# A change to a kernel

A Trainium2 kernel in raw Bass. Each change is traced through the code before it is run; then its result is given, and at the end why.

## The inputs

From the reference program:

~~~python
kernel_name = 'mk_gnn_ffn_d1_gnn_r16_9a5b85'
~~~

The reference program's inputs, by name, type and shape:

~~~text
x: float32 [3125, 256]
src: int32 [103125]
dst: int32 [103125]
L0_gnn_W_in: float32 [256, 256]
L0_gnn_b_in: float32 [256]
L0_gnn_W_out: float32 [256, 256]
L0_gnn_b_out: float32 [256]
L0_ffn_gamma: float32 [256]
L0_ffn_beta: float32 [256]
L0_ffn_Wr: float32 [256, 8]
L0_ffn_br: float32 [8]
L0_ffn_W1: float32 [8, 256, 512]
L0_ffn_b1: float32 [8, 512]
L0_ffn_W2: float32 [8, 512, 256]
L0_ffn_b2: float32 [8, 256]
~~~

## The kernel

This version passes the check below. Parts that the changes do not touch are left out, as marked.

~~~python
from contextlib import ExitStack
import concourse.bass as bass
from concourse import mybir
F32 = mybir.dt.float32
F16 = mybir.dt.float16
I32 = mybir.dt.int32
I16 = mybir.dt.int16
ALU = mybir.AluOpType
ACT = mybir.ActivationFunctionType
AX = mybir.AxisListType
ROUND = 1.5 * 2.0**23
def gnn_ffn(nc, x, src, dst, edges, W_inT, b_in, W_outT, b_out, gamma, beta, Wr, br, W1, b1, W2, b2, out):
    N, D = x.shape
    E = src.shape[0]
    NP = 125
    T = N // NP
    DK = D // 128
    WIN = 5
    NR = T // WIN
    Q = WIN * T
    SL = 2
    SLOTS = SL * NP
# ... lines 23 to 25 left out
    STEPS = 6
    PAIRS = [(t, min(2, T - t)) for t in range(0, T, 2)]
# ... lines 28 to 30 left out
    EARLY = T - WIN
    EC = E // NP
    assert N < 2**15 and EC % GRAN == 0
    assert N == NP * T and E % (GRAN * NP) == 0 and (E - SLOTS) % GRAN == 0
    NE, _, H = W1.shape
# ... lines 36 to 42 stand in the diff
    FU = 8
    FR = 4
# ... lines 45 to 53 left out
    y_dram = nc.dram_tensor("y_dram", (TOP * N, D), F32, kind="Internal").ap()
    xs_v = xs_dram.rearrange("(p t) f -> p t f", t=T)
    y_v = y_dram.rearrange("(k p t) f -> k p t f", k=TOP, t=T)
    out_v = out.rearrange("(p t) f -> p t f", t=T)
# ... lines 58 to 65 stand in the diff
        def sb(name, shape, dt):
            return ctx.enter_context(nc.sbuf_tensor(name, shape, dt))
        def sem(name):
            return ctx.enter_context(nc.semaphore(name))
# ... lines 70 to 72 left out
        v_a = sb("v_a", [128, T * 2 * D], F16)
        v_b = sb("v_b", [128, T * 2 * D], F16)
        ps = ctx.enter_context(nc.psum_tensor("ps", [128, 8, 512], F32))
        def over(buf, at, n, dt, parts=128):
            size = 4 if dt in (F32, I32) else 2
            assert at % size == 0
            v = buf[0:parts, at // 2:at // 2 + n * size // 2]
            return v if dt == F16 else v.bitcast(dt)
        def of_tile(flat, i, u, at, n):
            dt, size = flat.dtype, 2 if flat.dtype == F16 else 4
            tiles = flat.bitcast(mybir.dt.uint8).rearrange("p (i u b) -> p i u b", i=T // WIN, u=WIN)
            group = bass.ds(i, 1) if not isinstance(i, int) else slice(i, i + 1)
            return tiles[:, group, u, at * size:(at + n) * size].rearrange("p a b -> p (a b)").bitcast(dt)
        adj_w = adj[0:NP, 0:ADJ].rearrange("b (r q p) -> b r q p", r=NR, q=Q)
        va = v_a[0:NP, :].rearrange("p (t f) -> p t f", t=T)
        vb = v_b[0:NP, :].rearrange("p (t f) -> p t f", t=T)
# ... lines 89 to 96 stand in the diff
        covered = sb("covered", [1, 1], I32)
        at = (T - WIN) * T * NP * 2
        x_flat = over(adj, at, T * D, F32, NP)
        x_all = x_flat.rearrange("p (t f) -> p t f", t=T)
        at = 0
# ... lines 102 to 109 left out
        at = (WIN * T * NP * 2 + 3) // 4 * 4
# ... lines 111 to 113 left out
        at = digits_at
# ... lines 115 to 121 left out
        at = end
# ... lines 123 to 155 left out
        at = 0
# ... lines 157 to 166 left out
        x1 = adj[0:NP, :].bitcast(F32).rearrange("p (t r) -> p t r", t=T)[:, :, 0:D]
        XW = 2 * D
        EW = DK * H
        assert EW == HK * D and XW + 2 * EW + 2 * D <= REG
        ex8 = adj[:, :].bitcast(mybir.dt.uint8).rearrange("p (t r) -> p t r", t=T)
# ... lines 172 to 186 stand in the diff
        def taker(buf):
            used = [0]
            def take(n, dt, parts=128):
                v = over(buf, used[0], n, dt, parts)
                used[0] += (n * (4 if dt in (F32, I32) else 2) + 3) // 4 * 4
                assert used[0] <= (T * REG * 2 if buf is adj else T * 2 * D * 2), used
                return v
            return take
        fa = taker(v_a)
# ... lines 196 to 202 stand in the diff
        stats2 = fa(6, F32, NP)
        mv_t = fa(2, F32, NP)
        mv2 = fa(2 * T, F32, NP).rearrange("p (t s) -> p t s", s=2)
        ve2, sd2, rt2 = (fa(WIN, F32, NP) for _ in range(3))
        rr = fa(T, F32, NP)
        gb_max = fa(2, F32)
        gb_sq = fa(2, F32)
        xn_sq = fa(2, F32)
# ... lines 211 to 222 stand in the diff
        p_plus1 = fa(1, F32)
        w_top1, w_top2 = fa(T, F32, NP), fa(T, F32, NP)
# ... lines 225 to 232 stand in the diff
        xs_r = [xs_f[0:NP, j * 2 * D:(j + 1) * 2 * D] for j in range(3)]
        fb = taker(v_b)
        oh_pos = fb(T * TOP * 128, F16, NP).rearrange("p (n x c) -> p n x c", x=128, c=CB)
        oh1, oh2, tmp1, tmp2, both, sum_a, sum_b, pos = (fb(T * NE, F32, NP).rearrange("p (t e) -> p t e", t=T) for _ in range(8))
# ... lines 237 to 267 left out
        k_inv = fe(STEPS, F32, NP)
        deg_e = fe(T, F32, NP)
        term_e = fe(T * D, F32, NP).rearrange("p (t f) -> p t f", t=T)
        h_e = fe(T * D, F32, NP).rearrange("p (t f) -> p t f", t=T)
# ... lines 272 to 279 stand in the diff
        h_in = [sem(f"h_in{r}") for r in range(2)]
        h_out = [sem(f"h_out{r}") for r in range(3)]
# ... lines 282 to 289 stand in the diff
        out_sem = sem("out_sem")
        e_gathered = [sem(f"e_gathered{r}") for r in range(EU)]
        block = ctx.enter_context(nc.Block())
        HALVES = (slice(0, 112), slice(112, NP))
        RB = [0, 1, 2, 0, 1]
        DIGITS_AT, KEYS_AT, FIRST_AT = 2, 3, 5
        PRIOR = [(2, 0), (2, 0), (1, 0), (2, 1), (2, 1)]
        LAST = (STEPS - 1) * T
        def ring(d, u):
            return RB[(u - d) % WIN]
        def uses(i, u, d):
            w = (u - d) % WIN
            group = i + (u - d - w) // WIN
            return PRIOR[w][0] * group + PRIOR[w][1]
        def need(eng, s, value):
            if not (isinstance(value, int) and value <= 0):
                eng.wait_ge(s, value)
        def loaded(table, most):
            def load(j, eng):
                _, values = nc.values_load_multi_w_load_instructions(
# ... lines 310 to 312 left out
            return load
        experts = loaded(exp_of, NE - 1)
# ... lines 315 to 320 stand in the diff
        def first_groups(n):
            end = T if n == NPAIR + 2 else min(T, 2 * (n - FIRST_AT) + 2)
            return range(max(0, 2 * (n - FIRST_AT)), end)
        def win_cells(slot):
            return ps[:, 2 * slot:2 * slot + 2, :].rearrange("b k c -> b (k c)")[:, 0:WIN * 128]
        def key_block(r, which):
            in_bank = 8 // SL
            at = r % in_bank * SL * 128
# ... lines 329 to 333 left out
        def loop(eng, first, end, body):
            if end - first == 1:
                body(first)
            else:
                with eng.Fori(first, end) as i:
                    body(i)
        def step_groups(eng, s, t0, t1, tiles):
            first, end = t0 // WIN, t1 // WIN
            if s > 0:
                loop(eng, first, NE // 2, lambda i: tiles(i, True))
                first = NE // 2
            loop(eng, first, end, lambda i: tiles(i, False))
# ... lines 346 to 365 left out
        def _(sp):
            dst_v = dst.rearrange("(p e) -> p e", p=NP)
            for part in HALVES:
                sp.dma_start(dst_i32[part, :], dst_v[part, :]).then_inc(S["dst_in"], 16)
            for n, (t, m) in enumerate(PAIRS):
                sp.wait_ge(S["h_act"], tiles_to(n + 1))
                for part in HALVES:
                    sp.dma_start(h_v[part, t:t + m, :], h_f[n % 3][part, 0:m * D].rearrange("p (t f) -> p t f", t=m)).then_inc(h_out[n % 3], 16)
# ... lines 374 to 379 stand in the diff
                        if u == 0:
                            sp.wait_ge(S["h_used"], n + 2)
                        elif u > 1:
# ... lines 383 to 397 stand in the diff
                if has(0):
                    if u == 0:
                        sp.wait_ge(S["h_used"], n + 2)
                    elif u > 1:
                        sp.wait_ge(S["h_used"], n + 1)
                    sp.dma_start(h_ring[0:NP, u % 2, :],
                                 h_v[:, bass.ds(n, 1), :].rearrange("p a f -> p (a f)")).then_inc(h_in[u % 2], 16)
                if has(2):
                    sp.wait_ge(S["v_ready"], T + n - 1)
                    sp.dma_start(early_v[:, bass.ds(n - 2, 1), :].rearrange("p a f -> p (a f)"),
                                 v_early[ring(2, u)]).then_inc(early_out[ring(2, u)], 16)
            early_step(sp, early)
            for r, per in enumerate((2, 2, 1)):
                sp.wait_ge(early_out[r], 16 * per * (EARLY // WIN))
            sp.wait_ge(S["win_ps"], NR * T + 2)
            for part in HALVES:
                sp.dma_start(vb[part, 0:EARLY, :], early_v[part, 0:EARLY, :]).then_inc(S["early_back"], 16)
            step(0, EARLY, T)
# ... lines 416 to 424 stand in the diff
            sp.dma_start(br_bc, bc(br, NE)).then_inc(S["f_const"], 16)
            sp.dma_start(b1T, b1.rearrange("e (b h) -> h (e b)", h=128), allow_slow_non_contiguous=True).then_inc(S["f_const"], 16)
            def body(i, u, has):
                m = 5 * i + u
                n = LAST + m
                if has(0):
                    if u == 0:
                        sp.wait_ge(S["h_used"], n + 2)
# ... lines 433 to 441 stand in the diff
            last_step(sp, body)
            for r in range(FR):
                sp.wait_ge(y_out[r], 16 * (FT // FR))
            for i in range(NB):
                for part in HALVES:
                    sp.dma_start(y_in[i][0][part], y_v[0, part, i * WIN:(i + 1) * WIN, :]).then_inc(yc_in[0][i], 16)
            for i in range(NB):
                sp.wait_ge(S["comb_ok"], i + 1)
                for part in HALVES:
                    sp.dma_start(out_v[part, i * WIN:(i + 1) * WIN, :], x1[part, i * WIN:(i + 1) * WIN, :]).then_inc(out_sem, 16)
            sp.wait_ge(out_sem, 32 * NB)
        @block.gpsimd
        def _(pool):
# ... lines 455 to 464 left out
            g.partition_all_reduce(w_all3, w_abs, 128, bass.bass_isa.ReduceOp.max).then_inc(S["ball_ok"], 1)
            pool.wait_ge(S["start_ok"], 1)
            for r in range(NR):
# ... lines 468 to 473 stand in the diff
                pool.wait_ge(S["v_ready"], T * STEPS)
                for slot in range(3):
                    pool.wait_ge(h_out[slot], H_OUT[slot])
                g.dma_start(src_e, src.rearrange("(p e) -> p e", p=NP)).then_inc(S["e_in"], 16)
                g.dma_start(dst_i, dst.rearrange("(p e) -> p e", p=NP)).then_inc(S["e_in"], 16)
                g.dma_start(h_e, h_v).then_inc(S["e_in"], 16)
                g.dma_start(term_v, h_v).then_inc(S["e_rows"], 16)
# ... lines 481 to 486 left out
                with pool.Fori(0, STEPS) as s:
                    pool.wait_ge(S["e_rows"], s * 16 + 16)
                    pool.sem_inc(S["pool_turn"], 1)
                    for part in range(2):
                        with pool.Fori(0, EC // EU) as i:
                            for u in range(EU):
                                n = s * (2 * EC) + i * EU + (part * EC + u)
                                pool.wait_ge(S["e_mm"], n + 1)
                                pool.sem_inc(S["pool_turn"], 1)
                                g.tensor_copy(src_col[u], src_e[:, bass.ds(i * EU + u, 1)]).then_inc(S["e_col"], 1)
                                pool.wait_ge(S["e_col"], n + 1)
                                pool.sem_inc(S["pool_turn"], 1)
                                g.indirect_dma_start(rows_e[u], None, term_dram,
                                                     bass.IndirectOffsetOnAxis(ap=src_col[u], axis=0)).then_inc(e_gathered[u], 16)
                    pool.wait_ge(S["e_term"], s + 1)
                    pool.sem_inc(S["pool_turn"], 1)
# ... lines 503 to 508 stand in the diff
            g.memset(ones2, 1.0)
# ... lines 510 to 514 left out
            g.affine_select(out=ident2, in_=ident2, compare_op=ALU.not_equal, fill=1.0, base=0, pattern=[[-1, 128]], channel_multiplier=1)
# ... lines 516 to 534 stand in the diff
            g.iota(chunk16, [[CB, T * TOP // CB], [1, CB]], base=0, channel_multiplier=0,
                   allow_small_or_imprecise_dtypes=True).then_inc(S["rt_const"], 1)
            for r, per in enumerate((2, 2, 1)):
                pool.wait_ge(xs_out[r], 16 * per * NB)
            pool.wait_ge(S["idx_ok"], 1)
# ... lines 540 to 557 left out
        def _(act):
# ... lines 559 to 581 left out
            def features(n):
# ... lines 583 to 590 left out
                a.activation(va[:, t:t + m, 0:D], y.rearrange("p (t f) -> p t f", t=m), ACT.Copy,
                             scale=scale[0:NP, 0:1]).then_inc(S["hi_act"], 1)
            def window(r, i, u, slot=None):
# ... lines 594 to 596 left out
                row = bass.ds(r, 1) if not isinstance(r, int) else slice(r, r + 1)
# ... lines 598 to 614 left out
            def high(n0, s, i, u, bank):
                n = n0 + WIN * i + u
                act.wait_ge(S["tile_ps"], n + 1)
                act.wait_ge(S["v_ready"], T + n)
                a.activation(t_hi[0:NP, :], ps[0:NP, bank, 0:D], ACT.Copy,
                             scale=cinv[0:NP, s, bass.ds(WIN * i + u, 1)]).then_inc(S["hi_ok"], 1)
# ... lines 621 to 636 left out
                group(r)
# ... lines 638 to 663 stand in the diff
                if has(5):
                    act.wait_ge(S["xn2_ok"], m - 4)
                    need(act, xs_out[ring(5, u)], 16 * uses(i, u, 5))
                    a.activation(xs_r[ring(5, u)][:, 0:D], xn2[ring(5, u)], ACT.Copy, scale=xs_scale[0:NP, 0:1]).then_inc(S["xhi_ok"], 1)
                if has(0):
                    act.wait_ge(S["tile_ps"], n + 1)
                    act.wait_ge(S["h_used"], n + 2)
                    a.activation(t_hi[0:NP, :], ps[0:NP, RB[u], 0:D], ACT.Copy,
                                 scale=cinv[0:NP, STEPS - 1, bass.ds(m, 1)]).then_inc(S["hi_ok"], 1)
                if has(6):
# ... lines 674 to 693 stand in the diff
            for n in range(T * TOP // CB):
                act.wait_ge(S["rt_by_c"], n + 1)
                by_p = planes[:, n, 0:FT, :]
                a.activation(by_p, by_p, ACT.Copy, scale=p_plus1[0:NP, 0:1]).then_inc(S["rt_done"], 1)
            a.activation(gb_max, gb_max, ACT.Gelu)
            act.wait_ge(S["tables_ok"], 1)
# ... lines 700 to 724 left out
        def _(dve):
# ... lines 726 to 774 left out
            def normalise(n):
                t0, m = PAIRS[n]
# ... lines 777 to 852 left out
            half = SLOTS // 2
# ... lines 854 to 866 left out
            dve.sem_inc(S["h_used"], 2)
# ... lines 868 to 870 left out
            def early_low(i, u):
                dve.wait_ge(S["early_hi"], WIN * i + u + 1)
                v.tensor_tensor(v_early[RB[u]][:, D:2 * D], t_hi[0:NP, :], v_early[RB[u]][:, 0:D], ALU.subtract).then_inc(S["v_ready"], 1)
# ... lines 874 to 883 left out
            with dve.Fori(2, NR) as r:
# ... lines 885 to 899 stand in the diff
            v.drain().then_inc(S["cover_ok"], 1)
# ... lines 901 to 909 stand in the diff
                dve.wait_ge(S["e_in"], 48)
                v.tensor_copy(dst_e, dst_i)
                v.drain()
                with dve.Fori(0, STEPS) as s:
                    for part, (t0, count) in enumerate(PARTS):
# ... lines 915 to 920 left out
                        dve.wait_ge(S["e_rows"], s * 16 + 16)
# ... lines 922 to 931 left out
                    dve.sem_inc(S["e_term"], 1)
                dve.wait_ge(S["e_rows"], 16 * (STEPS + 2))
                v.memset(adj[:, :], 0.0)
                v.memset(v_b[:, :], 0.0)
# ... lines 936 to 955 stand in the diff
                v.tensor_tensor(gb_sq, gb_max, gb_max, ALU.mult)
# ... lines 957 to 960 left out
                v.tensor_scalar(xn_sq[:, 0:1], xn_sq[:, 0:1], 2.0, None, ALU.mult)
# ... lines 962 to 972 stand in the diff
                v.scalar_tensor_tensor(w_top[:, 0:NE], b1_all, 2.0, w_top[:, 0:NE], ALU.mult, ALU.add)
                v.drain()
                pow2(sh, ih, w_top[:, 0:NE], pow_i, pow_j)
                v.tensor_tensor(g2, ih, iw[:, NE:2 * NE], ALU.mult)
                v.drain().then_inc(S["wsc_ok"], 1)
            def body(i, u, has):
                m = 5 * i + u
                n = LAST + m
                def logits():
                    w = m - 8
                    dve.wait_ge(S["lg_ps"], w + 1)
                    v.tensor_tensor(lg[:, bass.ds(w, 1), :].rearrange("p a e -> p (a e)"), ps[0:NP, 6, 0:NE], br_bc[0:NP, :],
                                    ALU.add).then_inc(S["lg_ok"], 1)
                if has(8) and has(0):
# ... lines 987 to 995 stand in the diff
                    v.drain()
                    v.tensor_copy(mv2[:, bass.ds(m - 1, 1), :].rearrange("p a f -> p (a f)"), mv_t)
                    v.drain()
                if u == 0 and has(5):
                    v.tensor_scalar(ve2, mv2[:, bass.ds(5 * (i - 1), WIN), 1], 1 + 1e-5, 1e-5 ** 2, ALU.mult, ALU.add)
                    v.drain().then_inc(S["ve_ok"], 1)
                    dve.wait_ge(S["sd_ok"], i)
# ... lines 1003 to 1005 left out
                if has(5):
# ... lines 1007 to 1013 left out
                    v.tensor_tensor(xn2[ring(5, u)], xn2[ring(5, u)], ga_bc[0:NP, :], ALU.mult).then_inc(S["z_ok"], 1)
                if has(6):
                    w = m - 6
                    dve.wait_ge(S["xhi_ok"], w + 1)
                    xs = xs_r[ring(6, u)]
                    v.scalar_tensor_tensor(xs[:, D:2 * D], xn2[ring(6, u)], xs_scale[0:NP, 0:1], xs[:, 0:D],
# ... lines 1020 to 1032 stand in the diff
                                           ALU.mult, ALU.add).then_inc(S["psum_read"], 1)
                    v.drain()
                    if u % 2 == 0:
# ... lines 1036 to 1043 stand in the diff
            last_step(dve, body)
            v.drain()
            bte = [NP, T, NE]
            e8 = iota_e8[:, None, :].broadcast_to(bte)
# ... lines 1048 to 1068 left out
            v.tensor_reduce(per_p, both.rearrange("p t e -> p e t"), AX.X, ALU.add).then_inc(S["cnt_in"], 1)
# ... lines 1070 to 1126 left out
                v.tensor_tensor(by_c, by_p, along(chunk16, FT), ALU.mult).then_inc(S["rt_by_c"], 1)
# ... lines 1128 to 1195 left out
        def _(pe):
# ... lines 1197 to 1210 left out
            def transposed(n):
# ... lines 1212 to 1214 left out
                for b in range(DK):
                    for k in range(m):
                        at = (b * m + k) * NP
# ... lines 1218 to 1237 left out
            def key_transposes():
                pe.wait_ge(S["keys_ok"], 1)
                for r in range(NR):
                    for which, keys in enumerate((e_b, e_k)):
                        for k in range(SL):
                            at = r * SLOTS + k * NP
# ... lines 1244 to 1281 left out
                    last.then_inc(S["tile_ps"], 1)
# ... lines 1283 to 1288 left out
            def step(n0, s, source, t0, t1):
                def tiles(i):
                    for u in range(WIN):
                        t = WIN * i + u
                        n = n0 + t
                        pe.wait_ge(S["psum_read"], n + 1)
                        pe.wait_ge(S["v_ready"], T * (s + 1) - 1)
                        for a in range(T):
                            if a == T - 1:
                                pe.wait_ge(S["v_ready"], T * (s + 1))
                            last = te.matmul(ps[0:NP, u, :], of_tile(adj[0:NP, 0:ADJ], i, u, a * NP, NP),
                                             source[:, a, :], start=(a == 0), stop=(a == T - 1))
                        last.then_inc(S["tile_ps"], 1)
# ... lines 1302 to 1332 left out
            def body(i, u, has):
                m = 5 * i + u
                n = LAST + m
                if has(0):
# ... lines 1337 to 1340 left out
                    last.then_inc(S["tile_ps"], 1)
                if isinstance(i, int) and m == 0:
                    pe.wait_ge(S["pool_const"], 1)
                if has(6):
                    pe.wait_ge(S["xn2_ok"], m - 5)
                    need(pe, S["xnT_ok"], m - 6)
                    for b in range(DK):
                        last = te.transpose(ps[:, 4, b * 128:b * 128 + NP], xn2[ring(6, u)][:, b * 128:(b + 1) * 128], ident2[0:NP, 0:NP])
                    last.then_inc(S["xnT_ps"], 1)
# ... lines 1350 to 1356 stand in the diff
                    last.then_inc(S["lg_ps"], 1)
            last_step(pe, body)
            pe.wait_ge(S["cnt_in"], 1)
            te.matmul(ps[0:NP, 7, 0:NE], tri, per_p, start=True, stop=True)
            te.matmul(ps[:, 7, 8:8 + NE], ones2[0:NP, :], per_p, start=True, stop=True).then_inc(S["cnt_ok"], 1)
            for c in range(T * TOP):
                if c % CB == 0:
                    pe.wait_ge(S["rt_done"], c // CB + 1)
                last = te.matmul(ps[:, 0, 0:PL], oh_pos[:, c // CB, :, c % CB], planes[:, c // CB, :, c % CB],
# ... lines 1366 to 1372 stand in the diff
                if 2 <= j < 2 + LAG:
                    pe.wait_ge(S["xgT_ok"], j - 1)
                for b in range(2 * DK):
                    last = te.transpose(ps[:, r, :].bitcast(F16)[:, b * 128:(b + 1) * 128], x_g[u][:, b * 128:(b + 1) * 128], ident16)
                last.then_inc(S["xg_T"], 1)
            def hidden(j, b, home):
# ... lines 1379 to 1383 left out
                for n, (low, part) in enumerate(((0, 0), (0, 1), (1, 0))):
                    for k in range(DK):
                        at = k * H + b * 128
# ... lines 1387 to 1442 left out
        args.append(nc.dram_tensor(name, a.shape, mybir.dt.from_np(a.dtype), kind="ExternalInput").ap())
# ... lines 1444 to 1449 left out
~~~

## The check

Each version is built for the chip and then run in the instruction-level simulator with its race detector on. The run must end, and the outputs must be finite and agree with the reference within bounds. A version can fail by a data race, a semaphore race, a deadlock, NaN or inf, wrong values, a read of memory that it has not written, or a refusal by the build. The simulator fills memory that was never written with NaN and refuses most reads of bytes that still belong to an earlier tile.

## Change 1, to the kernel above

~~~diff
--- before.py
+++ after.py
@@ -36,7 +36,8 @@
     HK = H // 128
     TOP = 2
     WP = H // 128
-    assert DK * H == WP * D and STEPS - 2 == NE // 2 and WP <= WIN and NE // 2 < WIN
+    WH = DK * H // 2
+    assert DK * H == WP * D and STEPS - 2 == NE // 2 and WP <= WIN - 1 and NE // 2 < WIN and 2 * WH == HK * D
     FT = (TOP * N + NE * 127) // 128
     CB = 10
     assert T * TOP % CB == 0
@@ -58,8 +59,12 @@
     edge_rows = edges.rearrange("(j g) k -> j (g k)", g=GRAN)
     early_dram = nc.dram_tensor("early_dram", (N, 2 * D), F16, kind="Internal").ap()
     h_dram = nc.dram_tensor("h_dram", (N, D), F32, kind="Internal").ap()
+    hx_dram = nc.dram_tensor("hx_dram", (N, D), F32, kind="Internal").ap()
+    w16_dram = nc.dram_tensor("w16_dram", (NE * 2 * 128, 2 * WP * D), F16, kind="Internal").ap()
+    w16_v = w16_dram.rearrange("(e l k) (n w) -> e l k n w", e=NE, l=2, n=2)
     x_v = x.rearrange("(p t) f -> p t f", t=T)
     h_v = h_dram.rearrange("(p t) f -> p t f", t=T)
+    hx_v = hx_dram.rearrange("(p t) f -> p t f", t=T)
     early_v = early_dram.rearrange("(p t) f -> p t f", t=T)
     term_v = term_dram.rearrange("(p t) f -> p t f", t=T)
     with ExitStack() as ctx:
@@ -89,8 +94,12 @@
         cinv = sb("cinv", [128, STEPS, T], F32)
         h_ring = sb("h_ring", [128, 2, D], F32)
         t_hi = sb("t_hi", [128, D], F32)
-        w_piece = sb("w_piece", [128, D], F32)
-        w_max = sb("w_max", [128, 2 * NE * WP], F32)
+        w_hi16 = sb("w_hi16", [128, WH], F16)
+        w_max = sb("w_max", [128, 2 * NE * 2], F32)
+        w_top = sb("w_top", [128, 2 * NE], F32)[:, :]
+        w_all = sb("w_all", [128, 2 * NE], F32)[:, :]
+        sw = sb("sw", [128, 2 * NE], F32)[:, :]
+        iw = sb("iw", [128, 2 * NE], F32)[:, :]
         scale = sb("scale", [128, 2], F32)
         in_windows = sb("in_windows", [128, 1], F32)
         ones_col = sb("ones_col", [128, 1], F32)
@@ -172,15 +181,17 @@
         ex16 = adj[:, :].rearrange("p (t r) -> p t r", t=T)
         ex32 = adj[:, :].bitcast(F32).rearrange("p (t r) -> p t r", t=T)
         PARTS_W = ((0, 2), (1, 3))
-        PART_RAW = (3, 4)
         ex8_of = [adj[:, part * REG:T * REG].bitcast(mybir.dt.uint8).rearrange("p (t r) -> p t r", t=T - part) for part in PARTS_W[0]]
-        def w_part(part, low):
-            return ex16[:, part, XW + low * EW:XW + (low + 1) * EW].rearrange("p a w -> p (a w)")
         def w_block(part, layer, low, at, n):
             at = 2 * (XW + low * EW + at)
             return ex8_of[layer][:, bass.ds(part, 1), at:at + 2 * n].rearrange("p a w -> p (a w)").bitcast(F16)
-        def w_raw32(part):
-            return ex32[:, part, XW // 2:XW // 2 + EW].rearrange("p a w -> p (a w)")
+        def w_both(part):
+            return ex16[:, part, XW:XW + 2 * EW].rearrange("p a w -> p (a w)")
+        def w_spare(buf):
+            at = EARLY * 2 * D * 2
+            raw = [over(buf, at + k * WH * 4, WH, F32) for k in range(2)]
+            return raw, over(buf, at + 2 * WH * 4, WH, F16)
+        assert 2 * WH * 4 + WH * 2 <= WIN * 2 * D * 2
         def b2_part(part):
             at = XW // 2 + EW
             return ex32[:, part, at:at + D].rearrange("p a w -> p (a w)")
@@ -196,7 +207,7 @@
         ident2 = fa(128, F32)
         ident16 = fa(128, F16)
         ones2 = fa(128, F32)
-        bo_bc, ga_bc, be_bc = fa(D, F32), fa(D, F32), fa(D, F32)
+        ga_bc, be_bc = fa(D, F32), fa(D, F32)
         wr_sb = fa(DK * NE, F32).rearrange("k (b e) -> k b e", b=DK)
         br_bc = fa(NE, F32)
         lg = fa(T * NE, F32, NP).rearrange("p (t e) -> p t e", t=T)
@@ -211,12 +222,9 @@
         xs_scale = fa(2, F32)
         pow_i = fa(NE, I32)
         pow_j = fa(NE, I32)
-        sw, iw = fa(2 * NE, F32), fa(2 * NE, F32)
         sh, ih, g1, g2 = (fa(NE, F32) for _ in range(4))
-        w_top, w_all = fa(2 * NE, F32), fa(2 * NE, F32)
         b1T = fa(NE * HK, F32)
         b1_top, b1_all = fa(NE, F32), fa(NE, F32)
-        pow_w, pow_v = fa(2 * NE, I32), fa(2 * NE, I32)
         tri = fa(NP, F32, NP)
         iota_e8 = fa(NE, F32, NP)
         tile_row = fa(FT, F32)
@@ -225,8 +233,6 @@
         idx_g, idx_s = fa(FT, I32), fa(FT, I32)
         exp_of, part_of = (over(adj, ((T - 1) * REG + XW) * 2 + 4 * D * FR + n * 4 * FT, FT, I32)
                                       for n in range(2))
-        vfin = [fa(D, F32, NP) for _ in range(3)]
-        x_i = [fa(D, F32, NP) for _ in range(3)]
         xn2 = [fa(D, F32, NP) for _ in range(3)]
         xnT = fa(DK * NP, F32).rearrange("k (b p) -> k b p", b=DK)
         xs_f = fa(3 * 2 * D, F16)
@@ -272,8 +278,8 @@
         names = """dst_in w_in_in iotas ident_ok above_ok count_sum count_row_ok count_ok start_ok deg_ok scale_ok
             early_back early_hi gathered keys_ok keyT_ps keyT_q stats_ok std_ok bound_ok ball_ok xn_ok xT_ps xT_ok h_ps
             silu_ok hw_ps hi_act h_act v_ready oh_ready win_ps win_out tile_ps hi_ok psum_read h_used f_const pool_const bo_mat
-            xb_ok x1_ok ve_ok sd_ok z_ok xn2_ok xnT_ps xnT_ok lg_ps lg_ok xhi_ok xs_ok piece_in piece_used
-            b2_in w_top_ok w_all_ok w_hi w_lo wsc_ok ex_in ex_ok cnt_in cnt_ok rt_const rt_by_c rt_done tables_ok tok_ps idx_ok
+            ve_ok sd_ok z_ok xn2_ok xnT_ps xnT_ok lg_ps lg_ok xhi_ok xs_ok piece_used piece_hi w16_out
+            b2_in w_in w_top_ok w_all_ok b1_top_ok b1_all_ok wsc_ok hx_ok ex_in ex_ok cnt_in cnt_ok rt_const rt_by_c rt_done tables_ok tok_ps idx_ok
             pool_turn cover_sum cover_ps cover_ok term_ok e_const e_in e_col e_oh e_mm e_acc e_read e_term e_rows
             xg_T xgT_ok ffn_h gelu_ok hs_ok ffn_y y_ok y2_ok comb_ok""".split()
         S = {n: sem(n) for n in names}
@@ -282,8 +288,7 @@
         x_in = [sem(f"x_in{i}") for i in range(NB)]
         early_out = [sem(f"early_out{r}") for r in range(3)]
         xs_out = [sem(f"xs_out{r}") for r in range(3)]
-        xi_in = [sem(f"xi_in{r}") for r in range(3)]
-        w_raw_in = [sem(f"w_raw_in{layer}") for layer in range(2)]
+        piece_in = [sem(f"piece_in{r}") for r in range(2)]
         g_in = [sem(f"g_in{r}") for r in range(FU)]
         y_out = [sem(f"y_out{r}") for r in range(FR)]
         yc_in = [[sem(f"y{k}_in{i}") for i in range(NB)] for k in range(TOP)]
@@ -315,6 +320,16 @@
         parts = loaded(part_of, T - 3)
         def has_unit(i, u):
             return u > 0 and (not isinstance(i, int) or 1 <= i <= NE // 2)
+        def w_half(s, i, u):
+            e, half = bass.ds(2 * i + u // 2, 1), u % 2
+            if s % 2 == 1:
+                return W1[e, half * 128:half * 128 + 128, :].rearrange("a k h -> k (a h)"), "k (b h) -> k b h", 1
+            return W2[e, half * 256:half * 256 + 256, :].rearrange("a (b h) d -> h (a b) d", h=128), "k (b h) -> k b h", 2
+        def w16_half(s, i, u, low):
+            e, half = bass.ds(2 * i + u // 2, 1), u % 2
+            return w16_v[e, (s - 3):(s - 2), :, low, half * WH:(half + 1) * WH].rearrange("a b k w -> k (a b w)")
+        def step_dest(s):
+            return v_b if s % 2 == 0 else v_a
         H_OUT = [32 * len(range(slot, NPAIR, 3)) for slot in range(3)]
         def tiles_to(n):
             return min(T, 2 * n)
@@ -374,6 +389,13 @@
             for slot in range(3):
                 sp.wait_ge(h_out[slot], H_OUT[slot])
             def step(s, t0, t1):
+                raw, lo16 = w_spare(step_dest(s))
+                if s > 0:
+                    sp.wait_ge(S["tile_ps"], s * T)
+                def store(i, u):
+                    sp.wait_ge(S["piece_used"], (s - 1) * NE // 2 * WP + i * WP + (u + 3))
+                    sp.dma_start(w16_half(s, i, u, 0), w_hi16[:, :]).then_inc(S["w16_out"], 16)
+                    sp.dma_start(w16_half(s, i, u, 1), lo16).then_inc(S["w16_out"], 16)
                 def tiles(i, pieces):
                     for u in range(WIN):
                         n = s * T + WIN * i + u
@@ -383,15 +405,15 @@
                             sp.wait_ge(S["h_used"], n + 1)
                         sp.dma_start(h_ring[0:NP, u % 2, :],
                                      h_v[:, bass.ds(WIN * i + u, 1), :].rearrange("p a f -> p (a f)")).then_inc(h_in[u % 2], 16)
+                        if pieces and s > 2 and u >= 2:
+                            store(i, u - 2)
                         if pieces and u < WP:
-                            e = (s - 1) % 2 * NE // 2 + i
                             sp.wait_ge(S["piece_used"], (s - 1) * NE // 2 * WP + i * WP + (u + 1))
-                            if s <= 2:
-                                rows, cols = (u // 2) * 128, (u % 2) * D
-                                piece = W1[bass.ds(e, 1), rows:rows + 128, cols:cols + D]
-                            else:
-                                piece = W2[bass.ds(e, 1), u * 128:(u + 1) * 128, :]
-                            sp.dma_start(w_piece[:, :], piece.rearrange("a k h -> k (a h)")).then_inc(S["piece_in"], 16)
+                            piece, shape, b = w_half(s, i, u)
+                            to = raw[u % 2]
+                            sp.dma_start(to if b == 1 else to.rearrange(shape, b=b), piece).then_inc(piece_in[u % 2], 16)
+                        if pieces and s > 2 and u == WP:
+                            store(i, WP - 1)
                 step_groups(sp, s, t0, t1, tiles)
             def early(i, u, has):
                 n = WIN * i + u
@@ -416,9 +438,9 @@
             for s in range(1, STEPS - 1):
                 step(s, 0, T)
             sp.wait_ge(S["term_ok"], 1)
+            sp.wait_ge(S["hx_ok"], 48)
             def bc(v, n):
                 return bass.AP(v.tensor, 0, [[0, 128], [1, n]])
-            sp.dma_start(bo_bc, bc(b_out, D)).then_inc(S["f_const"], 16)
             sp.dma_start(ga_bc, bc(gamma, D)).then_inc(S["f_const"], 16)
             sp.dma_start(be_bc, bc(beta, D)).then_inc(S["f_const"], 16)
             sp.dma_start(wr_sb, Wr.rearrange("(b k) e -> k b e", k=128)).then_inc(S["f_const"], 16)
@@ -433,9 +455,18 @@
                     elif u > 1:
                         sp.wait_ge(S["h_used"], n + 1)
                     sp.dma_start(h_ring[0:NP, u % 2, :],
-                                 h_v[:, bass.ds(m, 1), :].rearrange("p a f -> p (a f)")).then_inc(h_in[u % 2], 16)
-                    need(sp, S["x1_ok"], m - 1)
-                    sp.dma_start(x_i[ring(0, u)], x_v[:, bass.ds(m, 1), :].rearrange("p a f -> p (a f)")).then_inc(xi_in[ring(0, u)], 16)
+                                 hx_v[:, bass.ds(m, 1), :].rearrange("p a f -> p (a f)")).then_inc(h_in[u % 2], 16)
+                if has_unit(i, u):
+                    e, layer = (u - 1) // 2, (u - 1) % 2
+                    part = bass.ds(WIN * i - WIN + PARTS_W[e][layer], 1)
+                    if u == 1:
+                        sp.wait_ge(S["tile_ps"], LAST + 5 * i)
+                        for k in range(2):
+                            row = b2[bass.ds(2 * i - 2 + k, 1), :].broadcast_to([128, D])
+                            sp.dma_start(b2_part(bass.ds(WIN * i - WIN + PARTS_W[k][0], 1)), row).then_inc(S["b2_in"], 16)
+                        sp.wait_ge(S["w16_out"], 32 * 2 * NE * 2)
+                    sp.dma_start(w_both(part), w16_v[bass.ds(2 * i - 2 + e, 1), layer:layer + 1, :, :, :].rearrange("a b k n w -> k (a b n w)")
+                                 ).then_inc(S["w_in"], 16)
                 if has(6):
                     sp.wait_ge(S["xs_ok"], m - 5)
                     sp.dma_start(xs_v[:, bass.ds(m - 6, 1), :].rearrange("p a f -> p (a f)"), xs_r[ring(6, u)]).then_inc(xs_out[ring(6, u)], 16)
@@ -468,6 +499,8 @@
                 g.indirect_dma_start(g_edges[:, r, :, :].rearrange("p s k -> p (s k)"), None, edge_rows,
                                      bass.IndirectOffsetOnAxis(ap=start_row[0:NP, r:r + 1], axis=0),
                                      ).then_inc(S["gathered"], 16)
+            pool.wait_ge(S["w_top_ok"], 1)
+            g.partition_all_reduce(w_all, w_top, 128, bass.bass_isa.ReduceOp.max).then_inc(S["w_all_ok"], 1)
             pool.wait_ge(S["cover_ok"], 1)
             fast = pool.value_load(covered[:, :], min_val=0, max_val=1)
             with pool.If(fast == 0):
@@ -503,6 +536,14 @@
                     g.dma_start(term_v, term_e).then_inc(S["e_rows"], 16)
                 pool.wait_ge(S["e_rows"], 16 * (STEPS + 1))
                 g.dma_start(h_v, term_e).then_inc(S["e_rows"], 16)
+                pool.wait_ge(S["e_rows"], 16 * (STEPS + 2))
+            for slot in range(3):
+                pool.wait_ge(h_out[slot], H_OUT[slot])
+            g.dma_start(hx_dram, h_dram).then_inc(S["hx_ok"], 16)
+            pool.wait_ge(S["hx_ok"], 16)
+            g.dma_start(hx_dram, x, max_dma_last_dim=8192, accum_op=ALU.add).then_inc(S["hx_ok"], 16)
+            pool.wait_ge(S["hx_ok"], 32)
+            g.dma_start(hx_dram, bass.AP(b_out.tensor, 0, [[0, N], [1, D]]), accum_op=ALU.add).then_inc(S["hx_ok"], 16)
             pool.wait_ge(S["term_ok"], 1)
             g.memset(ident2, 0.0)
             g.memset(ident16, 0.0)
@@ -516,19 +557,15 @@
             g.affine_select(out=ident16, in_=ident16, compare_op=ALU.not_equal, fill=1.0, base=0, pattern=[[-1, 128]], channel_multiplier=1)
             g.affine_select(out=tri, in_=tri, compare_op=ALU.is_gt, fill=0.0, base=0, pattern=[[1, NP]],
                             channel_multiplier=-1).then_inc(S["pool_const"], 1)
-            pool.wait_ge(S["f_const"], 96)
+            pool.wait_ge(S["f_const"], 80)
             def body(i, u, has):
                 m = 5 * i + u
-                if has(0):
-                    pool.wait_ge(xi_in[ring(0, u)], 16 * (uses(i, u, 0) + 1))
-                    g.tensor_tensor(x_i[ring(0, u)], x_i[ring(0, u)], bo_bc[0:NP, :], ALU.add).then_inc(S["xb_ok"], 1)
                 if has(5):
                     pool.wait_ge(S["z_ok"], m - 4)
                     g.tensor_tensor(xn2[ring(5, u)], xn2[ring(5, u)], be_bc[0:NP, :], ALU.add).then_inc(S["xn2_ok"], 1)
                 if isinstance(i, int) and m == WIN - 1:
-                    pool.wait_ge(S["w_top_ok"], 1)
-                    g.partition_all_reduce(w_all, w_top, 128, bass.bass_isa.ReduceOp.max)
-                    g.partition_all_reduce(b1_all, b1_top, 128, bass.bass_isa.ReduceOp.max).then_inc(S["w_all_ok"], 1)
+                    pool.wait_ge(S["b1_top_ok"], 1)
+                    g.partition_all_reduce(b1_all, b1_top, 128, bass.bass_isa.ReduceOp.max).then_inc(S["b1_all_ok"], 1)
             last_step(pool, body)
             pool.wait_ge(S["tile_ps"], LAST + T)
             g.iota(iota_xc, [[1, 128], [0, CB]], base=0, channel_multiplier=0, allow_small_or_imprecise_dtypes=True)
@@ -638,26 +675,27 @@
             high(0, 0, NR - 2, WIN - 1, early_bank(-1))
             early_high(NR - 2, WIN - 1)
             def step(n0, s, t0, t1):
-                def tiles(i):
+                raw, _ = w_spare(step_dest(s))
+                def tiles(i, pieces):
                     for u in range(WIN):
                         high(n0, s, i, u, u)
-                loop(act, t0 // WIN, t1 // WIN, tiles)
+                        if pieces and s > 2 and u < WP:
+                            count = (s - 1) * NE // 2 * WP + i * WP + u
+                            act.wait_ge(piece_in[u % 2], 16 * ((s - 1) * NE + (u // 2 + 1)) + 32 * i)
+                            need(act, S["w16_out"], 32 * count - 32 * NE * 2)
+                            a.activation(w_hi16[:, :], raw[u % 2], ACT.Copy,
+                                         scale=sw[:, bass.ds((s - 3) * NE + 2 * i + u // 2, 1)]).then_inc(S["piece_hi"], 1)
+                step_groups(act, s, t0, t1, tiles)
             step(0, 0, EARLY, T)
             for s in range(1, STEPS - 1):
+                if s == 3:
+                    act.wait_ge(S["wsc_ok"], 1)
                 step(s * T, s, 0, T)
             def body(i, u, has):
                 m = 5 * i + u
                 n = LAST + m
                 if isinstance(i, int) and m == WIN:
-                    act.wait_ge(S["wsc_ok"], 1)
-                if has_unit(i, u):
-                    e, layer = (u - 1) // 2, (u - 1) % 2
-                    unit = WP * (i - 1) + u - 1
-                    act.wait_ge(w_raw_in[layer], 16 * (2 * (i - 1) + e + 1))
-                    if u == WP:
-                        act.wait_ge(S["w_lo"], unit)
-                    a.activation(w_part(bass.ds(WIN * i - WIN + PARTS_W[e][layer], 1), 0), w_raw32(bass.ds(WIN * i - WIN + PART_RAW[layer], 1)),
-                                 ACT.Copy, scale=sw[:, bass.ds(layer * NE + 2 * i - 2 + e, 1)]).then_inc(S["w_hi"], 1)
+                    act.wait_ge(S["wsc_ok"], 2)
                 if u == 0 and has(5):
                     act.wait_ge(S["ve_ok"], i)
                     a.activation(sd2, ve2, ACT.Sqrt).then_inc(S["sd_ok"], 1)
@@ -674,20 +712,6 @@
                     act.wait_ge(S["xnT_ps"], m - 5)
                     need(act, S["lg_ps"], m - 6)
                     a.activation(xnT, ps[:, 4, 0:DK * 128].rearrange("k (b p) -> k b p", b=DK)[:, :, 0:NP], ACT.Copy).then_inc(S["xnT_ok"], 1)
-                if u == 0 and has_unit(i, 1):
-                    act.wait_ge(S["tile_ps"], n)
-                    for k in range(2):
-                        e = b2[bass.ds(2 * i - 2 + k, 1), :].broadcast_to([128, D])
-                        act.dma_start(b2_part(bass.ds(WIN * i - WIN + PARTS_W[k][0], 1)), e).then_inc(S["b2_in"], 16)
-                if u in (0, 2, 3) and has_unit(i, 1):
-                    for layer in ((0, 1) if u == 0 else (u - 2,)):
-                        if u > 0:
-                            act.wait_ge(S["w_lo"], WP * (i - 1) + layer + 1)
-                        e = bass.ds(2 * i - 2 + (u > 0), 1)
-                        weights = (W1[e, :, :].rearrange("a (b k) h -> k (a b) h", k=128) if layer == 0 else
-                                   W2[e, :, :].rearrange("a (b h) d -> h (a b) d", h=128))
-                        act.dma_start(w_raw32(bass.ds(WIN * i - WIN + PART_RAW[layer], 1)).rearrange("p (b w) -> p b w", b=DK if layer == 0 else HK),
-                                     weights).then_inc(w_raw_in[layer], 16)
             last_step(act, body)
             act.wait_ge(S["ex_in"], 1)
             a.activation(ex2, m2, ACT.Exp).then_inc(S["ex_ok"], 1)
@@ -885,15 +909,41 @@
                 group(r)
             early(NR - 2, WIN - 1)
             early_low(NR - 2, WIN - 1)
+            def pow2(scale_out, inv_out, square, pi, pj):
+                v.tensor_scalar(pi, square.bitcast(I32), 24, None, ALU.logical_shift_right)
+                v.drain()
+                v.tensor_scalar(pj, pi, -1.0, 203.0, ALU.mult, ALU.add)
+                v.tensor_scalar(pi, pi, 51.0, None, ALU.add)
+                v.drain()
+                v.tensor_scalar(scale_out.bitcast(I32), pj, 23, None, ALU.logical_shift_left)
+                v.tensor_scalar(inv_out.bitcast(I32), pi, 23, None, ALU.logical_shift_left)
+                v.drain()
+            def weight_scales():
+                dve.wait_ge(S["w_all_ok"], 1)
+                v.tensor_tensor(w_all, w_all, w_all, ALU.mult)
+                v.drain()
+                pow2(sw, iw, w_all, w_top.bitcast(I32), w_max[:, 0:2 * NE].bitcast(I32))
+                v.drain().then_inc(S["wsc_ok"], 1)
             def step(s, dest, t0, t1):
+                raw, lo16 = w_spare(step_dest(s))
                 def tiles(i, pieces):
                     for u in range(WIN):
+                        if s > 2 and not pieces and u == WIN - 1:
+                            dve.wait_ge(S["w16_out"], 32 * NE * 2 * (s - 2))
                         result(s, i, u, dest)
                         if pieces and u < WP:
                             count = (s - 1) * NE // 2 * WP + i * WP + u
-                            dve.wait_ge(S["piece_in"], 16 * count + 16)
-                            v.tensor_reduce(w_max[:, bass.ds(count, 1)], w_piece[:, :], AX.X, ALU.max,
-                                            apply_absolute_value=True).then_inc(S["piece_used"], 1)
+                            if s <= 2:
+                                dve.wait_ge(piece_in[u % 2], 16 * ((s - 1) * NE + (u // 2 + 1)) + 32 * i)
+                                v.tensor_reduce(w_max[:, bass.ds(count, 1)], raw[u % 2], AX.X, ALU.max,
+                                                apply_absolute_value=True).then_inc(S["piece_used"], 1)
+                            else:
+                                dve.wait_ge(S["piece_hi"], count - NE * 2 * 2 + 1)
+                                v.scalar_tensor_tensor(lo16, raw[u % 2], sw[:, bass.ds((s - 3) * NE + 2 * i + u // 2, 1)],
+                                                       w_hi16[:, :], ALU.mult, ALU.subtract).then_inc(S["piece_used"], 1)
+                    if s == 2 and not pieces:
+                        v.tensor_reduce(w_top, w_max[:, :].rearrange("p (e b) -> p e b", b=2), AX.X, ALU.max)
+                        v.drain().then_inc(S["w_top_ok"], 1)
                 step_groups(dve, s, t0, t1, tiles)
             dve.wait_ge(S["cover_ps"], 1)
             v.tensor_scalar(covered[:, :], ps[0:1, 7, 0:1], float(E), None, ALU.is_equal)
@@ -901,9 +951,11 @@
             fast = dve.value_load(covered[:, :], min_val=0, max_val=1)
             for r, per in enumerate((2, 2, 1)):
                 dve.wait_ge(early_out[r], 16 * per * (EARLY // WIN))
-            dve.sem_inc(S["piece_used"], 1)
+            dve.sem_inc(S["piece_used"], 2)
             step(0, vb, EARLY, T)
             for s in range(1, STEPS - 1):
+                if s == 3:
+                    weight_scales()
                 step(s, vb if s % 2 == 0 else va, 0, T)
             with dve.If(fast == 0):
                 dve.wait_ge(S["e_const"], 1)
@@ -936,20 +988,10 @@
                 v.memset(cinv[:, STEPS - 1, :], 0.0)
                 v.drain()
             v.drain().then_inc(S["term_ok"], 1)
-            def pow2(scale_out, inv_out, square, pi, pj):
-                v.tensor_scalar(pi, square.bitcast(I32), 24, None, ALU.logical_shift_right)
-                v.drain()
-                v.tensor_scalar(pj, pi, -1.0, 203.0, ALU.mult, ALU.add)
-                v.tensor_scalar(pi, pi, 51.0, None, ALU.add)
-                v.drain()
-                v.tensor_scalar(scale_out.bitcast(I32), pj, 23, None, ALU.logical_shift_left)
-                v.tensor_scalar(inv_out.bitcast(I32), pi, 23, None, ALU.logical_shift_left)
-                v.drain()
             def scales():
-                dve.wait_ge(S["f_const"], 96)
-                v.tensor_reduce(w_top, w_max[:, :].rearrange("p (e b) -> p e b", b=WP), AX.X, ALU.max)
+                dve.wait_ge(S["f_const"], 80)
                 v.tensor_reduce(b1_top, b1T.rearrange("p (e b) -> p e b", e=NE), AX.X, ALU.max, apply_absolute_value=True)
-                v.drain().then_inc(S["w_top_ok"], 1)
+                v.drain().then_inc(S["b1_top_ok"], 1)
                 v.tensor_reduce(gb_max[:, 0:1], ga_bc, AX.X, ALU.max, apply_absolute_value=True)
                 v.tensor_reduce(gb_max[:, 1:2], be_bc, AX.X, ALU.max, apply_absolute_value=True)
                 v.drain()
@@ -962,11 +1004,9 @@
                 v.tensor_scalar(xn_sq[:, 1:2], xn_sq[:, 1:2], 2.0 * D, None, ALU.mult)
                 v.drain()
                 pow2(xs_scale[:, 0:1], xs_scale[:, 1:2], xn_sq[:, 0:1], pow_i[:, 0:1], pow_j[:, 0:1])
-                dve.wait_ge(S["w_all_ok"], 1)
-                v.tensor_tensor(w_all, w_all, w_all, ALU.mult)
+                dve.wait_ge(S["b1_all_ok"], 1)
                 v.tensor_tensor(b1_all, b1_all, b1_all, ALU.mult)
                 v.drain()
-                pow2(sw, iw, w_all, pow_w, pow_v)
                 v.tensor_scalar(w_top[:, 0:NE], w_all[:, 0:NE], xn_sq[:, 1:2], 2.0 * D, ALU.mult, ALU.mult)
                 v.tensor_scalar(g1, iw[:, 0:NE], xs_scale[:, 1:2], None, ALU.mult)
                 v.drain()
@@ -987,9 +1027,6 @@
                     logits()
                 if has(1):
                     xt = x1[:, bass.ds(m - 1, 1), :].rearrange("p a f -> p (a f)")
-                    dve.wait_ge(S["xb_ok"], m)
-                    v.scalar_tensor_tensor(xt, vfin[ring(1, u)], scale[0:NP, 1:2], x_i[ring(1, u)], ALU.mult, ALU.add).then_inc(S["x1_ok"], 1)
-                    v.drain()
                     v.bn_stats(stats2, xt)
                     v.drain()
                     v.bn_aggr(mv_t, stats2)
@@ -1020,13 +1057,6 @@
                                            ALU.mult, ALU.subtract).then_inc(S["xs_ok"], 1)
                 if has(8) and not has(0):
                     logits()
-                if has_unit(i, u):
-                    e, layer = (u - 1) // 2, (u - 1) % 2
-                    part = bass.ds(WIN * i - WIN + PARTS_W[e][layer], 1)
-                    dve.wait_ge(S["w_hi"], WP * (i - 1) + u)
-                    v.scalar_tensor_tensor(w_part(part, 1), w_raw32(bass.ds(WIN * i - WIN + PART_RAW[layer], 1)),
-                                           sw[:, bass.ds(layer * NE + 2 * i - 2 + e, 1)], w_part(part, 0),
-                                           ALU.mult, ALU.subtract).then_inc(S["w_lo"], 1)
                 if has(0):
                     dve.wait_ge(S["hi_ok"], n + 1)
                     v.scalar_tensor_tensor(t_hi[0:NP, :], ps[0:NP, RB[u], D:2 * D], cinv[0:NP, STEPS - 1, bass.ds(m, 1)], t_hi[0:NP, :],
@@ -1036,8 +1066,8 @@
                         dve.wait_ge(h_in[0], 16 * (3 * ((STEPS - 1) * NB + i) + u // 2 + 1))
                     else:
                         dve.wait_ge(h_in[1], 16 * (2 * ((STEPS - 1) * NB + i) + u // 2 + 1))
-                    v.scalar_tensor_tensor(vfin[RB[u]], h_ring[0:NP, u % 2, :], scale[0:NP, 0:1], t_hi[0:NP, :],
-                                           ALU.mult, ALU.add).then_inc(S["h_used"], 1)
+                    v.scalar_tensor_tensor(x1[:, bass.ds(m, 1), :].rearrange("p a f -> p (a f)"), t_hi[0:NP, :], scale[0:NP, 1:2],
+                                           h_ring[0:NP, u % 2, :], ALU.mult, ALU.add).then_inc(S["h_used"], 1)
                     v.drain()
                 if isinstance(i, int) and m == WIN - 1:
                     scales()
@@ -1350,7 +1380,7 @@
                 if has(7):
                     pe.wait_ge(S["xnT_ok"], m - 6)
                     if isinstance(i, int) and m == 7:
-                        pe.wait_ge(S["f_const"], 96)
+                        pe.wait_ge(S["f_const"], 80)
                     need(pe, S["lg_ok"], m - 7)
                     for b in range(DK):
                         last = te.matmul(ps[0:NP, 6, 0:NE], xnT[:, b, :], wr_sb[:, b, :], start=(b == 0), stop=(b == DK - 1))
@@ -1366,7 +1396,7 @@
                                  start=(c == 0), stop=(c == T * TOP - 1))
             last.then_inc(S["tok_ps"], 1)
             pe.wait_ge(S["tables_ok"], 1)
-            pe.wait_ge(S["w_lo"], 2 * NE)
+            pe.wait_ge(S["w_in"], 16 * 2 * NE)
             def transposed(j):
                 u, r = j % FU, j % 2
                 pe.wait_ge(g_in[u], 16 * (j // FU + 1))
~~~

### Trace

1. Hunks in the diff's order.
 - Sizes: `WH = DK * H // 2`, plus asserts.
 - DRAM: `hx_dram`, `w16_dram` and their views.
 - SBUF: `w_piece` goes; `w_hi16`, `w_top`, `w_all`, `sw`, `iw` become own tensors; `w_max` shrinks to `2 * NE * 2`.
 - Helpers `w_both`, `w_spare`; `w_part`, `w_raw32` go.
 - `fa` arena: `bo_bc`, `pow_w`, `pow_v`, `vfin`, `x_i` go.
 - Semaphores: `piece_hi`, `w16_out`, `w_in`, `b1_top_ok`, `b1_all_ok`, `hx_ok`, `piece_in[2]` come; `xb_ok`, `x1_ok`, `w_hi`, `w_lo`, `xi_in`, `w_raw_in` go.
 - SP: half-weight loads into the destination buffer's spare end, `store` of fp16 pieces, packed loads in the last step, `hx_v` instead of `h_v`.
 - Pool: early `partition_all_reduce` of `w_top`; three DMAs build `hx_dram`; no bias add.
 - ACT: `tiles(i, pieces)` converts a piece in steps 3 and 4.
 - DVE: maxima in steps 1 and 2, low parts in 3 and 4, `weight_scales`, `x1` written directly.
 - PE: `f_const` 80, `w_in` for `w_lo`.

2. Sizes. `STEPS = 6` and `STEPS - 2 == NE // 2` give NE = 8. The old W1 piece used rows `(u // 2) * 128` and columns `(u % 2) * D`. With `WP <= WIN - 1` and units in expert pairs `u // 2` in {0, 1}, WP = 4, so H = 512. Four such pieces cover a W1 matrix at D = 256, DK = 2, HK = 4. Then WH = 512. There are `NE // 2 * WP` = 16 units per step and 32 in steps 1 and 2, matching the 32 columns of the new `w_max`.

3. Spare region. `at = EARLY * 2 * D * 2` starts at tile T-5. The raws take 2 * 2048 bytes and `lo16` 1024, in all 5120, and the assert allows `WIN * 2 * D * 2` = 5120. Does a load land on live data? The destination of step s was the source of step s-1. SP waits `S["tile_ps"], s * T`, which is all matmuls of that step. In step s, DVE writes tiles below T-5 in groups 0 to 3. Group 4 overwrites the raws only after DVE's own use of them, and `lo16` (tile T-1) only after `w16_out` reaches `32 * NE * 2 * (s - 2)`. That is 512 at s=3, or 16 units at 32 each. These two waits close it for the matmuls' reads and for `lo16`.

4. Ring of two raws. DVE starts with `sem_inc(S["piece_used"], 2)`. The load of unit c waits for c+1, so c-1 pieces are done, that is units 0 to c-2. Unit c-2 was the last one in that raw. `piece_in[u % 2]` has one load in flight: unit c+2 is issued after unit c was consumed. The wait `16 * ((s - 1) * NE + (u // 2 + 1)) + 32 * i` gives 16 at s=1, i=0, u=0; 128 at s=1, i=3, u=3; 144 at s=2, i=0, u=0. Eight loads per semaphore per step give 128, so these fit. The Trainium skill's page on DMA asks for one semaphore per in-flight slot, and this keeps to it.

5. Space. Removed: `w_piece` 1024 bytes, and 128 from `w_max`. Added: `w_hi16` 1024 and four times 64. The net is +128 bytes per partition. The allocations on the left-out lines prevent a total, so no sum is formed.

6. Scales. At s=2, group 4, `w_top` is reduced from `w_max`; the last piece reduce was in group 3, with a whole group of results between. Then `w_top_ok` reaches 1, Pool reduces to `w_all` and raises `w_all_ok`. Can Pool be held before that? Its wait stands before `cover_ok` and after the gathers, and DVE does not need Pool within steps 1 and 2 on the printed lines. `weight_scales` waits `w_all_ok`, runs `pow2` and raises `wsc_ok` to 1. ACT waits for 1 before s=3. `w_max` and `w_top` serve as integer scratch after their last readers. Closed.

7. Step 3, unit 0 by hand (s=3, i=0, u=0). SP loads `raw[0]` after `piece_used` >= `(s - 1) * NE // 2 * WP + 0 + 1` = 33; the value is 2 + 32 = 34, so it goes.
 - ACT: `count = (s - 1) * NE // 2 * WP + i * WP + u` = 2 * 8 // 2 * 4 = 32.
 - `act.wait_ge(piece_in[0], 16 * (2 * 8 + 1))` = 272. The increments are 256 from steps 1 and 2 plus 16, met.
 - `need(act, S["w16_out"], 32 * count - 32 * NE * 2)` = 1024 - 512 = 512.

8. Is anything able to bring `w16_out` to 512 here? The name is new, and its only increments are the two in `store(i, u)`, 16 each. `store` is called only for `pieces and s > 2`. Before unit 0 of step 3 no store has run, so the value is 0. In the loop the value is an expression of the register `i`, so `need` does not skip it.

9. Could the first store run ahead of ACT? `store(0, 0)` at s=3 waits `piece_used` >= 32 + 0 + 3 = 35. DVE raises it from 34 to 35 only after `dve.wait_ge(S["piece_hi"], count - NE * 2 * 2 + 1)` = 32 - 32 + 1 = 1. `piece_hi` is raised only by the ACT activation standing behind the wait for 512. The cycle is ACT -> `w16_out` -> SP store -> `piece_used` -> DVE -> `piece_hi` -> ACT.

10. Does the other arithmetic show the origin to be 32 units, as in `NE * 2 * 2`? DVE subtracts `NE * 2 * 2` = 32 for `piece_hi`. ACT subtracts only `NE * 2` = 16 units, although 32 maxima units come before the first conversion. Its threshold is thus 16 units (512) too high throughout; a demand of "all earlier units stored" would be 0 at count 32. Another WP does not rescue it: with WP = 2 the offset would fit, but `piece_in` with `(s - 1) * NE` and `PARTS_W` with four units would not, and DVE's `piece_hi` would be wrong.

11. Remaining places. `f_const` now has five DMAs, 80, matching the printed waits. `hx_dram` is built by three DMAs with waits of 16 and 32 between and 48 at SP, so the accumulates never overlap. The last step's `S["w16_out"], 32 * 2 * NE * 2` = 1024 is 32 stored units, consistent. `w_in` gets four units in each of four groups, 16 * 16 = 256, which is PE's `16 * 2 * NE`. The last step is not reached.

12. Weighing. Steps 3 to 6 show no earlier race or uninitialised read on the printed lines. The ACT wait at the first unit of step 3 needs 512 from a semaphore that stands at 0 and depends on ACT itself. This holds on every schedule. A refusal over space cannot be totalled but has only 128 bytes of growth behind it. The forecast is a deadlock at the start of step 3.

Verdict before the run: it deadlocks (chance of passing: 3 in 100).

### Result

The version deadlocked.

~~~text
DeadlockException: Deadlock detected!
simulate(): machine quiescent with 14 timeline(s) still parked — deadlock:
  Core 0: DVE waits for ACT, ACT waits for SP, SP waits for DVE.
  The program has branches, so an instruction said to be still to come may never run.
  Core 0: DVE is stuck at I-21380 (FusedRegOps, just before kernel.py:942): piece_hi (Sem151) is 0 and must be >= 1. ACT I-2645 (Activation, kernel.py:686) would add 1, but comes 1 instruction after I-21027, where ACT is stuck; 7 more instructions would add to it.
  Core 0: ACT is stuck at I-21027 (FusedRegOps, just before kernel.py:686): w16_out (Sem152) is 0 and must be >= 512. SP I-486 (DMACopy, kern
~~~

## Trying a fix

Steps 7 to 10 found this fault. The message's ACT wait before kernel.py:686, `w16_out` 0 against 512, is step 7's threshold; DVE's `piece_hi` 0 against 1 is step 9's cycle. The SP part is cut off. Subtracting step 10's 32 units gives 0.

~~~diff
--- before.py
+++ after.py
@@ -683,5 +683,5 @@
                             count = (s - 1) * NE // 2 * WP + i * WP + u
                             act.wait_ge(piece_in[u % 2], 16 * ((s - 1) * NE + (u // 2 + 1)) + 32 * i)
-                            need(act, S["w16_out"], 32 * count - 32 * NE * 2)
+                            need(act, S["w16_out"], 32 * count - 32 * NE * 2 * 2)
                             a.activation(w_hi16[:, :], raw[u % 2], ACT.Copy,
                                          scale=sw[:, bass.ds((s - 3) * NE + 2 * i + u // 2, 1)]).then_inc(S["piece_hi"], 1)
~~~

The threshold becomes 0 at count 32, 32 at count 33 and 512 at count 48, so each conversion waits for exactly the earlier units' stores. SP stores unit 0 in tile 2, after result 0 only, so unit 1 is not blocked in a cycle. The same wait guards `w_hi16` and, through `piece_hi`, `lo16`. No space is added. The risk is a second fault in the unreached last step or `hx_dram`. Chance of passing: 77 in 100.

The patched version passed the check.

The run confirms that the ring is gone and that everything that the run reaches after it, the last step included, passes; the patched version was not run on a chip. It cures the fault: each conversion waits for exactly the earlier stores, and no overlap or part of the change is given up. The forecast's "after result 0 only" is incomplete: `store(0, 0)` also waits for `piece_used` >= 35, which needs DVE's low part of unit 0.

## Why change 1 failed

The rule is that a wait can pass only if enough increments can come without the waiting engine moving on. It comes from the code's order of waits and increments. Before the change ACT converted the weights in the last step, with no store behind them. Its waits used `w_lo` and `unit = WP * (i - 1) + u - 1`, both counted from the first converted unit, so no measured piece entered the threshold. A chip would hang likewise.

The trace in hindsight. Steps 7 to 9 decided it, and step 10 found the origin of the error. The message confirms the two thresholds and the ring of the three engines; its printed part ends before SP's wait, so the 34 against 35 rests on the code. Recounted without a difference: 5120 spare bytes, 272, net +128 bytes, 80 and 256. Step 5 left the space total open because of left-out allocations; a build and a complete run settle that this version fits. Step 11's claims about the last step were not reached in the failing run; the patched version, which leaves the SP wait at 1024 and the DVE waits as they were, ran through them.

To carry over. When a running unit count includes phases that never raise the semaphore waited on, evaluate the threshold at the first unit of the first phase that does, and follow who must move before the first increment can come.
